# A change to a kernel

A Trainium2 kernel in raw Bass. Each change is traced through the code before it is run; then its result is given, and at the end why.

## The kernel

This version passes the check below. Parts that the changes do not touch are left out, as marked.

~~~python
from contextlib import ExitStack
import concourse.bass as bass
import numpy as np
from concourse import mybir
F32 = mybir.dt.float32
F32R = mybir.dt.float32r
BF16 = mybir.dt.bfloat16
ALU = mybir.AluOpType
ACT = mybir.ActivationFunctionType
AX = mybir.AxisListType.X
D = 128
B = 8
# ... lines 13 to 15 left out
T = NPATCH + 1
N = B * T
HALF = N // 2
HB = B // 2
H = 8
HD = D // H
VW = HD + 1
# ... lines 23 to 25 left out
PARTS = 32
# ... lines 27 to 53 left out
        self.layer, self.E, self.U, self.gated = layer, experts, unroll, gated
        self.cols = 3 * hidden if gated else 2 * hidden + hidden // D
        self.I = experts // unroll
        self.n0 = self.k0 = self.i0 = 0
        self.C = hidden // D
        self.F = 2 * hidden if gated else hidden
        self.S = 2 * self.C
# ... lines 61 to 69 left out
def tower(nc, patches, consts, sel_d, cols_d, mats_d, route_d, rows_eo, bias_rows,
          w_moe, b2_moe, out):
    ctx = ExitStack()
    with ctx:
# ... lines 74 to 78 left out
        def const(name, k=None, w=None):
            at, width = CONST_AT[name]
            if k is not None:
                at, width = at + k * w, w
            return cst[:, at:at + width]
# ... lines 84 to 97 left out
        qm = sb("qm", [D, H, N])
        vtok = sb("vtok", [T, B, H, VW])
        vtok2 = sb("vtok2", [T, 2, H, HD])
        ea = sb("ea", [T, 2, H, T])
        eb = sb("eb", [T, 2, H, T])
        eat = sb("eat", [T, 2, H, T])
        sm = sb("sm", [T, 2, 6, H])
        ytok = sb("ytok", [T, B, D])
        ktok = ytok
# ... lines 107 to 110 left out
        decay = sb("decay", [D, 2, T])
# ... lines 112 to 116 left out
        g1m = sb("g1m", [D, H])
# ... lines 118 to 124 left out
        gT = sb("gT", [64, N])
        stack = sb("stack", [D, 2, N], BF16)
        cb = sb("cb", [D, 2, N])
        ab = sb("ab", [D, 4, HALF])
        tb = sb("tb", [D, 2, HALF])
        gb = sb("gb", [D, 4, HALF])
        vs = sb("vs", [D, 2, N])
        identb = sb("identb", [D, D], BF16)
        def eb_of(b):
            return eb[:, b % 2] if b % 4 < 2 else vs[0:T, b % 2, :].rearrange("p (h n) -> p h n", h=H)
        aff = sb("aff", [TT, NT * 16])
        rings = [sb(f"w{m.layer}_sb", [D, m.U, m.cols]) for m in (MOES[0], MOES[2])]
        w_sb = [rings[0], rings[0], rings[1], rings[1]]
        xr = sb("xr", [D, 2, N], F32R)
# ... lines 139 to 144 stand in the diff
        def pair(k, rows=D):
            return ps[0:rows, 2 * k:2 * k + 2, 0:HALF]
        def two(ap):
            return ap.rearrange("p (a n) -> p a n", a=2)
        def img(ap):
            return ap.rearrange("p (b t) -> p b t", b=B)
        names = """ld_const ld_sel ld_col ld_mat0 ld_mat1 ld_route ld_patch ld_eo ld_bias ld_shared
        dve_chain
        noise_abs noise_root wn_ready emb_g emb_clamped emb_e emb_x emb_proj h_ready
        ln_centred ln_squared ln_var ln_log ln_rstd ln_out ln_post x_split pool_ready identb_ready
        a0_w a0_n a0_qa a0_max a0_inv a0_wsum a0_sq a0_ms a0_log a0_rinv a0_q a0_vF a0_vT a0_vtok a0_scores a0_ea_in a0_eb_in a0_ea a0_eb a0_eT a0_eat a0_v2
# ... lines 156 to 163 stand in the diff
        RT_E = {0: 1, 2: 2, 3: 2}
        RT_T = {0: 2, 1: 4, 2: 6, 3: 7}
        RT_READY = {0: 3, 1: 5, 2: 7, 3: 8}
        moe_done = sem("moe_done")
# ... lines 168 to 170 left out
        def wait(eng, s, value):
            if isinstance(value, int) and value <= 0:
                return
            eng.wait_ge(s, value)
        block = ctx.enter_context(nc.Block())
        def mat(name):
            return mats[:, MAT[name], :]
        def c_(name):
            return col[:, COL[name]:COL[name] + 1]
        @block.sync
        def _(sp):
            sp.dma_start(col[:, :], cols_d).then_inc(S["ld_col"], 16)
            sp.dma_start(eo_rows[:, :, :], rows_eo.rearrange("(o a) n -> o a n", o=1).broadcast_to([D, 2, D])).then_inc(S["ld_eo"], 16)
            sp.dma_start(mats[:, 0:MATS_FIRST, :], mats_d[:, 0:MATS_FIRST, :]).then_inc(S["ld_mat0"], 16)
            sp.dma_start(xp[:, :, :], patches).then_inc(S["ld_patch"], 16)
            sp.dma_start(cst[:, :], consts).then_inc(S["ld_const"], 16)
# ... lines 187 to 190 left out
            sp.dma_start(bias_bc[:, :], bias_rows.rearrange("(o n) -> o n", o=1).broadcast_to([D, 32])).then_inc(S["ld_bias"], 16)
            sp.dma_start(mats[:, MATS_FIRST:, :], mats_d[:, MATS_FIRST:, :]).then_inc(S["ld_mat1"], 16)
            for m in MOES:
                L = m.layer
                def load(i, u):
# ... lines 196 to 198 left out
                    if L > 0 and isinstance(i, int) and i == 0:
                        prev = MOES[L - 1]
                        sp.wait_ge(X["g_used"], prev.k0 + (prev.E - prev.U + u + 1) * prev.S)
                    if not (isinstance(i, int) and i == 0):
                        sp.wait_ge(X["g_used"], ((i - 1) * m.U + u + 1) * m.S + m.k0)
                    src = w_moe[L][e] if isinstance(e, int) else w_moe[L][bass.ds(e, 1)].rearrange("o p n -> p (o n)")
                    sp.dma_start(w_sb[L][:, u, 0:m.cols], src).then_inc(w_loaded[u], 16)
                if m.gated:
                    sp.dma_start(ws_sb[:, :], w_moe[L][0]).then_inc(S["ld_shared"], 16)
# ... lines 208 to 220 left out
        def _(pe):
            def mm(o, lhsT, rhs, start=True, stop=True, **kw):
                return nc.tensor.matmul(o, lhsT, rhs, start=start, stop=stop, **kw)
            def full(k, lhsT, src, start=True, stop=True):
                for a in range(2):
                    last = mm(ps[:, 2 * k + a, 0:HALF], lhsT, src[:, a * HALF:(a + 1) * HALF], start, stop)
                return last
            def halves(k, lhsT, src, ready):
                for a in range(2):
                    mm(ps[:, 2 * k + a, 0:HALF], lhsT, src[:, a * HALF:(a + 1) * HALF]).then_inc(ready, 1)
# ... lines 231 to 253 left out
            def to_tokens(src, banks, ready):
                for b in range(B):
                    last = nc.tensor.transpose(ps[0:T, banks + b // HB, (b % HB) * D:(b % HB + 1) * D],
                                               src[:, b * T:(b + 1) * T], const("ident"))
                last.then_inc(ready, 1)
# ... lines 259 to 266 left out
            def scores_ji(b, k, ready):
                for a in range(2):
                    last = mm(ps[0:T, 2 * k + a, 0:HALF].rearrange("p (h t) -> p h t", h=4), t[1][:, b * T:(b + 1) * T],
                              qm[:, 4 * a:4 * a + 4, b * T:(b + 1) * T])
                last.then_inc(ready, 1)
# ... lines 272 to 302 left out
            def to_features(done, ready):
                for b in range(B):
                    pe.wait_ge(done, b + 1)
                    last = nc.tensor.transpose(ps[:, b // HB, (b % HB) * T:(b % HB + 1) * T], ytok[:, b, :],
                                               const("ident")[0:T, 0:T])
                last.then_inc(ready, 1)
# ... lines 309 to 330 left out
            def experts(m, src):
                L = m.layer
# ... lines 333 to 386 left out
                if not m.gated:
                    if L == 0:
                        pe.wait_ge(S["ld_bias"], 4 * 16)
                    for a in range(2):
                        mm(ps[:, 6 + a, 0:HALF], b2_sb[L][:, :], gT[0:m.E, a * HALF:(a + 1) * HALF],
                           False, True).then_inc(moe_done, 1)
            def open_sum(m, src, res_src):
                full(3, const("ident"), res_src, True, False)
                if m.gated:
# ... lines 396 to 400 left out
                    for a in range(2):
                        pe.wait_ge(rt["shared_g"], a + 1)
                        mm(ps[:, 6 + a, 0:HALF], ws_sb[:, 2 * D:3 * D], gb[:, a, :], False, False).then_inc(rt["shared_h"], 1)
# ... lines 404 to 413 left out
            for k, name in enumerate(("a1q", "a1k", "a1v")):
                full((0, 1, 2)[k], mat(name), xn).then_inc(S["a1_qkv"], 1)
# ... lines 416 to 423 left out
            for b in range(B):
                last = mm(ps[:, b // HB, (b % HB) * T:(b % HB + 1) * T], kv[:, b, :], t[0][:, b * T:(b + 1) * T])
            last.then_inc(S["a1_o"], 1)
            pe.wait_ge(S["a1_orelu"], 1)
            full(1, mat("a1p"), t[3]).then_inc(S["a1_p"], 1)
            pe.wait_ge(S["a1_x1"], 1)
            for c in range(NFF1):
                if c == 3:
                    pe.wait_ge(S["a1_h1"], 1)
                full(c % 3, mat(f"a1f1_{c}"), t[5]).then_inc(S["a1_f1"], 1)
            for c in range(NFF1):
                pe.wait_ge(S["a1_h1"], c + 1)
                last = full(3, mat(f"a1f2_{c}"), h1[:, c, :], c == 0, c == NFF1 - 1)
# ... lines 437 to 442 left out
            pe.wait_ge(S["h_ready"], 10)
            ln(4, h)
# ... lines 445 to 470 stand in the diff
            ln(5, h)
            pe.wait_ge(S["ln_out"], 12)
            ln(6, xn)
            pe.wait_ge(S["ln_post"], 1)
            pe.wait_ge(S["h_ready"], 14)
            route(MOES[2], hx, h)
            experts(MOES[2], hx)
# ... lines 478 to 503 stand in the diff
            pe.wait_ge(S["ln_out"], 20)
            route(MOES[3], xn, h)
            experts(MOES[3], xn)
        @block.scalar
        def _(act):
            def fn(o, i, f, **kw):
                return nc.scalar.activation(o, i, f, **kw)
            eps_ln = const("eps")[:, 0:1]
            eps_rms = const("eps")[:, 1:2]
            def half(ap, a):
                return ap[:, a * HALF:(a + 1) * HALF]
            def ln(k):
                for a in range(2):
                    act.wait_ge(S["ln_centred"], 2 * k + a + 1)
                    fn(half(sq, a), ps[:, a, 0:HALF], ACT.Square).then_inc(S["ln_squared"], 1)
                for a in range(2):
                    act.wait_ge(S["ln_var"], 2 * k + a + 1)
                    fn(half(lnv, a), ps[:, 2 + a, 0:HALF], ACT.Ln, bias=eps_ln).then_inc(S["ln_log"], 1)
                for a in range(2):
                    act.wait_ge(S["ln_log"], 2 * k + a + 1)
                    fn(half(rstd, a), half(lnv, a), ACT.Exp, scale=-0.5).then_inc(S["ln_rstd"], 1)
# ... lines 525 to 533 left out
            act.wait_ge(S["ld_const"], 16)
            fn(bnst[:, 0, :], col[:, COL["bn_v_q"]:COL["bn_v_q"] + NBN], ACT.Sqrt, bias=eps_ln).then_inc(S["bn_std"], 1)
            nc.scalar.preload_act_table_set("natural_log_exp_and_others")
            act.wait_ge(S["emb_clamped"], 1)
            fn(t[2][:, 0:BANK], t[0][:, 0:BANK], ACT.Exp).then_inc(S["emb_e"], 1)
            fn(small[:, 4:5], c_("l3dl"), ACT.Exp, scale=-1.0).then_inc(S["a3_lam"], 1)
            act.wait_ge(S["a3_lnlam"], 1)
            fn(small[:, 6:7], small[:, 5:6], ACT.Ln).then_inc(S["a3_lam"], 1)
            act.wait_ge(S["a3_lnlam"], 2)
            fn(decay[:, 0, :], const("index"), ACT.Exp, scale=small[:, 6:7])
            fn(decay[:, 1, :], const("index"), ACT.Exp, scale=small[:, 7:8]).then_inc(S["a3_dec"], 1)
            ln(0)
            for a in range(2):
                act.wait_ge(S["a0_w"], a + 1)
                fn(half(sq, a), ps[:, 4 + a, 0:HALF], ACT.Square).then_inc(S["a0_sq"], 1)
            for a in range(2):
                act.wait_ge(S["a0_ms"], a + 1)
                fn(half(lnv, a), ps[:, 2 + a, 0:HALF], ACT.Ln, bias=eps_rms).then_inc(S["a0_log"], 1)
            for a in range(2):
                act.wait_ge(S["a0_log"], a + 1)
                fn(half(rstd, a), half(lnv, a), ACT.Exp, scale=-0.5).then_inc(S["a0_rinv"], 1)
            act.wait_ge(S["a0_n"], 1)
            fn(t[2][:, :], t[0][:, :], ACT.Identity, scale=c_("g3")).then_inc(S["a0_vF"], 1)
# ... lines 557 to 560 left out
            for b in range(-1, B):
                if 0 <= b:
                    act.wait_ge(S["a0_eT"], b + 1)
                    wait(act, S["a0_y"], b - 1)
                    fn(eat[:, b % 2].rearrange("p (a h) n -> p a (h n)", a=2), pair(2, T), ACT.Copy).then_inc(S["a0_eat"], 1)
                if b + 1 < B:
                    act.wait_ge(S["a0_ea_in"], b + 2)
                    fn(ea[:, (b + 1) % 2], ea[:, (b + 1) % 2], ACT.Exp).then_inc(S["a0_ea"], 1)
                    act.wait_ge(S["a0_eb_in"], b + 2)
                    fn(eb_of(b + 1), eb_of(b + 1), ACT.Exp).then_inc(S["a0_eb"], 1)
            act.wait_ge(S["a0_yT"], 1)
            fn(two(t[3][:, :]), pair(0), ACT.Copy).then_inc(S["a0_yF"], 1)
            def route(m):
                R = rt
                if m.gated:
# ... lines 576 to 578 left out
                    for a in range(2):
                        act.wait_ge(R["shared_h"], a + 1)
                        fn(ab[:, a, :], ps[:, 2 + 2 * a, 0:HALF], ACT.Silu).then_inc(R["shared_a"], 1)
                    return
                if m.layer != 1:
                    act.wait_ge(R["d"], RT_E[m.layer])
                    n = NT * 9 if m.layer == 0 else NT
                    fn(r_s[:, 4, 0:n], r_s[:, 3, 0:n], ACT.Exp).then_inc(R["e"], 1)
                act.wait_ge(R["gT"], RT_T[m.layer])
                fn(gT[0:m.E, 0:4 * TT], ps[0:m.E, 2, 0:4 * TT], ACT.Copy)
                fn(gT[0:m.E, 4 * TT:N], ps[0:m.E, 3, 0:N - 4 * TT], ACT.Copy).then_inc(R["ready"], 1)
            def experts(m, func):
                L = m.layer
                def body(i):
                    for u in range(m.U):
# ... lines 594 to 597 left out
                        fn(two(cb[:, u % 2, :]), pair(2), ACT.Copy).then_inc(X["cb_ready"], 1)
                        for s in range(m.S):
                            k = n * m.S + s + m.k0
                            act.wait_ge(X["h_ready"], k + 1)
                            wait(act, X["g_ready"], k - 3)
                            if m.gated:
                                fn(ab[:, s, :], ps[:, 2 * s, 0:HALF], func).then_inc(X["a_ready"], 1)
                            else:
                                at = 2 * m.C * D + s // 2
                                bias = w_sb[L][:, u, at:at + 1]
                                fn(ab[:, s % 4, :], ps[:, s % 4, 0:HALF], func, bias=bias).then_inc(X["a_ready"], 1)
# ... lines 609 to 620 left out
            for k in range(3):
                act.wait_ge(S["a1_qkv"], k + 1)
                last = bn(two(t[k][:, :]), pair(k), k)
            last.then_inc(S["a1_v"], 1)
            act.wait_ge(S["a1_tr"], 2)
            fn(vtok1[:, :, :].rearrange("p (a b) n -> p a (b n)", a=2), ps[0:T, 2:4, :], ACT.Copy).then_inc(S["a1_tok"], 1)
            act.wait_ge(S["a1_o"], 1)
            fn(two(t[3][:, :]), pair(0), ACT.Relu).then_inc(S["a1_orelu"], 1)
            act.wait_ge(S["a1_p"], 1)
            bn(two(t[4][:, :]), pair(1), 3).then_inc(S["a1_prelu"], 1)
            for c in range(NFF1):
                act.wait_ge(S["a1_f1"], c + 1)
                bn(two(h1[:, c, :]), pair(c % 3), 5 + c).then_inc(S["a1_h1"], 1)
            act.wait_ge(S["a1_f2"], 1)
            bn(two(t[6][:, :]), pair(3), 4).then_inc(S["a1_y"], 1)
# ... lines 636 to 640 left out
            act.wait_ge(S["a2_qkv"], 1)
            fn(two(t[0][:, :]), pair(0), ACT.Sigmoid, bias=c_("l2bq")).then_inc(S["a2_in"], 1)
            act.wait_ge(S["a2_qkv"], 2)
# ... lines 644 to 649 stand in the diff
            act.wait_ge(S["a2_einp"], 1)
            fn(t[6][:, :], t[6][:, :], ACT.Exp).then_inc(S["a2_e"], 1)
            for d in range(1, H):
                act.wait_ge(S["a2_vs"], d)
                wait(act, S["a2_t"], d - 1)
                fn(two(vs[:, d % 2, :]), pair(3), ACT.Copy).then_inc(S["a2_vse"], 1)
            ln(5)
            ln(6)
            route(MOES[2])
            nc.scalar.preload_act_table_set("gelu_and_others")
# ... lines 660 to 674 stand in the diff
            route(MOES[3])
            experts(MOES[3], ACT.Silu)
        @block.vector
        def _(dve):
            V = nc.vector
            chain = [0]
            def link(ins):
                chain[0] += 1
                ins.then_inc(S["dve_chain"], 1)
                dve.wait_ge(S["dve_chain"], chain[0])
            def bc(ap, *shape):
                return ap.broadcast_to(list(shape))
            def half(ap, a):
                return ap[:, a * HALF:(a + 1) * HALF]
            def per_img(cols_):
                return bc(cols_.unsqueeze(2), D, B, T)
            def pair4(k, rows=D):
                return ps[0:rows, 2 * k:2 * k + 2, 0:HALF].rearrange("p a (b t) -> p a b t", b=HB)
            def img4(ap):
                return ap.rearrange("p (a b t) -> p a b t", a=2, b=HB)
            def ln(k, o=None):
                for a in range(2):
                    dve.wait_ge(S["ln_rstd"], 2 * k + a + 1)
                    V.tensor_tensor((xn if o is None else o)[:, a * HALF:(a + 1) * HALF], ps[:, a, 0:HALF],
                                    rstd[:, a * HALF:(a + 1) * HALF], ALU.mult).then_inc(S["ln_out"], 1)
# ... lines 700 to 728 left out
            dve.wait_ge(S["ld_const"], 16)
            V.scalar_tensor_tensor(img(h[:, :])[:, :, 1:T], ps[:, 2, :].rearrange("p (b t) -> p b t", b=B), c_("b3"),
                                   bc(const("pos").unsqueeze(1), D, B, NPATCH), ALU.add, ALU.add).then_inc(S["h_ready"], 2)
            V.tensor_tensor(mat("a0qT"), mat("a0qT"), mat("a0dT"), ALU.add)
            V.tensor_tensor(mat("a0q"), mat("a0q"), mat("a0d"), ALU.add).then_inc(S["a0_wsum"], 1)
            link(V.tensor_scalar(g1m[:, :], const("headmask"), c_("g1"), 1.0 / HD ** 0.5, ALU.mult, ALU.mult))
            V.tensor_copy(identb[:, :], const("ident")).then_inc(S["identb_ready"], 1)
            dve.wait_ge(S["a3_lam"], 1)
            link(V.tensor_scalar(small[:, 4:5], small[:, 4:5], 1.0, None, ALU.add))
            link(V.reciprocal(small[:, 4:5], small[:, 4:5]))
            V.tensor_scalar(small[:, 5:6], small[:, 4:5], 0.01, 0.99, ALU.mult, ALU.add).then_inc(S["a3_lnlam"], 1)
            dve.wait_ge(S["a3_lam"], 2)
            V.tensor_scalar(small[:, 7:8], small[:, 6:7], -1.0, None, ALU.mult).then_inc(S["a3_lnlam"], 1)
# ... lines 742 to 762 left out
            def value_rows(ready, done):
                dve.wait_ge(ready, 1)
                for a in range(2):
                    last = V.tensor_copy(vtok[:, a * HB:(a + 1) * HB, :, 0:HD].rearrange("p b h d -> p (b h) d"),
                                         ps[0:T, a, :].rearrange("p (n d) -> p n d", d=HD))
                last.then_inc(done, 1)
# ... lines 769 to 782 left out
            def y_rows(b, eps, extra, ready, done):
                dve.wait_ge(ready, b + 1)
                rows = ps[0:T, 6 + b % 2, 0:H * VW].rearrange("p (h d) -> p h d", h=H)
                den = rows[:, :, HD:VW]
                r = sm[:, b % 2, 4, :]
                yb = ytok[:, b, :].rearrange("p (h d) -> p h d", h=H)
                if eps:
                    link(V.tensor_scalar(sm[:, b % 2, 5, :].unsqueeze(2), den, eps, None, ALU.add))
                    den = sm[:, b % 2, 5, :].unsqueeze(2)
                link(V.reciprocal(r.unsqueeze(2), den))
                last = V.tensor_tensor(yb, rows[:, :, 0:HD], bc(r.unsqueeze(2), T, H, HD), ALU.mult)
                if extra:
                    link(last)
                    last = V.tensor_tensor(ytok[:, b, :], ytok[:, b, :], ps[0:T, 6 + b % 2, H * VW:H * VW + D], ALU.add)
                last.then_inc(done, 1)
# ... lines 798 to 818 left out
            def route(m):
# ... lines 820 to 841 left out
                if m.gated:
                    for a in range(2):
                        dve.wait_ge(R["shared_a"], a + 1)
                        V.tensor_tensor(gb[:, a, :], ab[:, a, :], ps[:, 3 + 2 * a, 0:HALF], ALU.mult).then_inc(R["shared_g"], 1)
# ... lines 846 to 856 left out
                if m.layer in (0, 2):
                    V.tensor_tensor(r_s[:, 3, 0:rows], r_s[:, 1, 0:rows], r_s[:, 0, 0:rows], ALU.subtract).then_inc(R["d"], 1)
# ... lines 859 to 866 left out
                    else:
                        link(V.tensor_tensor(re(r_oh[3]), re(r_oh[0]), re(r_oh[1]), ALU.add))
                        g4 = r_oh[3][:, 0:n].rearrange("p (k r e) -> p k r e", k=NT, e=8)
                        for k in range(NT):
                            last = V.tensor_tensor(gates[:, k, :].rearrange("p (g e) -> p g e", g=8), g4[:, k, 1:9, :],
                                                   bc(g4[:, k, 0, :].unsqueeze(2), TT, 8, 8), ALU.mult)
                        link(last)
                elif m.layer == 1:
                    link(V.tensor_copy(gates[:, :, 0:E], re(r_oh[0])))
                else:
# ... lines 877 to 881 left out
                    link(V.reciprocal(r_s[:, 4, 0:rows], r_s[:, 3, 0:rows]))
                    link(V.tensor_tensor(gates[:, :, 0:E], re(r_oh[0]), along(r_s[:, 4, 0:rows]), ALU.mult))
                w = min(m.E, PARTS)
                for g in range(m.groups):
                    src, r = gates[:, :, g * PARTS:g * PARTS + w], res[:, :, g * PARTS:g * PARTS + w]
                    for j in range(3):
                        cpy = V.tensor_copy(parts[:, :, g, j, 0:w], src if j == 0 else r)
                        if j < 2:
                            link(cpy)
                            link(V.tensor_tensor(r, src if j == 0 else r, parts[:, :, g, j, 0:w], ALU.subtract))
                cpy.then_inc(R["parts"], 1)
                dve.wait_ge(R["gT"], RT_T[m.layer])
                for g in range(m.groups):
# ... lines 895 to 907 stand in the diff
                    for u in range(m.U):
# ... lines 909 to 918 stand in the diff
                                dve.wait_ge(X["cb_ready"], n + 1 + m.n0)
                            if m.gated:
                                dve.wait_ge(X["h_ready"], k + 1)
                                wait(dve, X["g_ready"], k - 1)
                                V.tensor_tensor(tb[:, s, :], cb_a, ps[:, 2 * s + 1, 0:HALF], ALU.mult).then_inc(X["t_ready"], 1)
                                dve.wait_ge(X["t_ready"], k - m.k0 + 1)
                            dve.wait_ge(X["a_ready"], k + 1)
# ... lines 926 to 932 stand in the diff
                        body(i, False)
                body(m.I - 1, True)
                for a in range(2):
                    if m.gated:
                        dve.wait_ge(X["g_used"], m.k0 + m.E * m.S - 1 + a)
                    else:
                        dve.wait_ge(moe_done, 2 * L + a + 1)
                    V.tensor_copy(half(h, a), ps[:, 6 + a, 0:HALF]).then_inc(S["h_ready"], 1)
# ... lines 941 to 946 left out
            V.tensor_copy(ktok[:, :, :].rearrange("p (a b) n -> p a (b n)", a=2), ps[0:T, 0:2, :]).then_inc(S["a1_tok"], 1)
            dve.wait_ge(S["a1_kv"], 1)
            V.tensor_tensor(kv[:, :, :], ps[:, 4:6, :].rearrange("p a (b n) -> p (a b) n", n=D),
                            bc(const("blk_kv").unsqueeze(1), D, B, D), ALU.mult).then_inc(S["a1_kvm"], 1)
# ... lines 951 to 961 left out
            q, k_, v = t[0], t[1], t[2]
            dve.wait_ge(S["a2_in"], 1)
            link(V.tensor_reduce(sums[:, 0, :], img(q[:, :]), AX, ALU.add))
            dve.wait_ge(S["a2_in"], 2)
# ... lines 966 to 979 stand in the diff
            link(V.tensor_reduce(sums[:, 4, :].rearrange("p (a b) -> p a b", a=2), pair4(3), AX, ALU.max))
            V.tensor_tensor(img4(t[6][:, :]), pair4(3),
# ... lines 982 to 987 stand in the diff
            link(V.tensor_reduce(sums[:, 5, :], img(t[6][:, :]), AX, ALU.add))
            link(V.reciprocal(sums[:, 6, :], sums[:, 5, :]))
# ... lines 990 to 995 stand in the diff
                    wait(dve, S["a2_A"], d)
                    V.tensor_tensor(two(t[3 + (d + 1) % 2][:, :]), two(q[:, :]), pair(0), ALU.mult).then_inc(S["a2_qk"], 1)
                dve.wait_ge(S["a2_A"], d + 1)
                if d == 0:
                    V.tensor_tensor(two(t[5][:, :]), two(v[:, :]), pair(1), ALU.mult).then_inc(S["a2_t"], 1)
                else:
                    dve.wait_ge(S["a2_vse"], d)
                    wait(dve, S["a2_acc"], d - 2)
                    V.tensor_tensor(two(t[7 + d % 2][:, :]), two(vs[:, d % 2, :]), pair(1), ALU.mult).then_inc(S["a2_t"], 1)
            dve.wait_ge(S["a2_acc"], H - 1)
            V.tensor_tensor(t[5][:, :], t[5][:, :], t[9][:, :], ALU.mult).then_inc(S["a2_r"], 1)
            for a in range(2):
                dve.wait_ge(S["a2_out"], a + 1)
                V.scalar_tensor_tensor(half(h, a), ps[:, 4 + a, 0:HALF], c_("l2bo"), half(h, a),
# ... lines 1010 to 1015 left out
            V.tensor_scalar(hx[:, :], hx[:, :], c_("l2g"), c_("l2b"), ALU.mult, ALU.add).then_inc(S["ln_post"], 1)
            split_x(hx, 2)
# ... lines 1018 to 1046 stand in the diff
            V.tensor_tensor(h[:, :], h[:, :], t[5][:, :], ALU.add).then_inc(S["h_ready"], 2)
            ln(9)
            split_x(xn, 3)
# ... lines 1050 to 1052 left out
        def _(pool):
            nc.gpsimd.memset(parts[:, :, :, :, :], 0.0)
            nc.gpsimd.memset(vtok[:, :, :, :], 1.0).then_inc(S["pool_ready"], 1)
            pool.wait_ge(S["a0_vtok"], 1)
            for b in range(B):
                pool.wait_ge(S["a0_inv"], b + 1)
# ... lines 1059 to 1068 stand in the diff
    def put(name, a):
        at, w = CONST_AT[name]
        c[:a.shape[0], at:at + a.shape[1]] = a
    put("ident", np.eye(D))
    put("mean", np.full((D, D), 1.0 / D))
    put("centre", np.eye(D) - 1.0 / D)
    put("blk_mean", blk / HD)
    put("blk_one", blk)
    put("blk_kv", blk * 0.125)
    put("headmask", np.kron(np.eye(H), np.ones((HD, 1))))
    put("rev", np.tile(16.0 - np.arange(16), (D, 1)))
    put("index", np.tile(np.arange(T, dtype=np.float64), (D, 1)))
    put("causal", np.triu(np.ones((T, T))))
# ... lines 1082 to 1084 left out
    put("perm", np.concatenate([np.kron(np.roll(np.eye(H), d, axis=0), np.eye(HD)) for d in range(1, H)], axis=1))
# ... lines 1086 to 1090 left out
def kernel(**inputs):
# ... lines 1092 to 1117 left out
    col.update(l2bo=x["L2_attn_b_out"], l2g=x["L2_ffn_ln_g"], l2b=x["L2_ffn_ln_b"], l3bo=x["L3_attn_b_out"],
               l3dl=np.repeat(x["L3_attn_decay_logits"], HD), l3g=x["L3_attn_ln_g"], l3b=x["L3_attn_ln_b"])
    mat = {"w3": x["L0_tok_W3_w"].T, "a0qT": x["L0_attn_qkv_w"].T, "a0dT": x["L0_attn_delta_w"].T,
# ... lines 1121 to 1160 left out
~~~

## The check

Each version is built for the chip and then run in the instruction-level simulator with its race detector on. The run must end, and the outputs must be finite and agree with the reference within bounds. A version can fail by a data race, a semaphore race, a deadlock, NaN or inf, wrong values, a read of memory that it has not written, or a refusal by the build. The simulator fills memory that was never written with NaN and refuses most reads of bytes that still belong to an earlier tile. The race detector takes semaphore waits and drains, with what follows from them, as order. Queue order serves between TensorE's matmuls and transposes, except in the row-tile case below; on another engine it does not order a compute instruction's write after an earlier compute instruction's read, whatever the distance. It also counts as data races, when nothing orders them, two engines on one PSUM bank and 32-partition quadrant, reads included; two matmuls from different row tiles of one tiling mode into one bank and quadrant; and two Pool instructions in which different Q7 cores both read or both write the same 16 partitions, the cores being counted from each operand's start partition. A wait on an engine's compute instruction covers its earlier compute instructions. Most reads of SBUF or PSUM bytes last written under another tensor's name are refused, padding included.

## Change 1, to the kernel above

~~~diff
--- before.py
+++ after.py
@@ -139,6 +139,14 @@
         wr = sb("wr", [D, 2, 2, max(m.F for m in MOES)], F32R)
         ws_sb = sb("ws_sb", [D, 384])
         b2_sb = [sb(f"b2_{m.layer}", [m.E, D]) for m in MOES[:3]]
+        wr_flat = wr[:, :, :, :].rearrange("p a b n -> p (a b n)")
+        perm_r = wr_flat[:, 0:7 * D]
+        vr = wr_flat[:, 7 * D:7 * D + 2 * N].rearrange("p (a n) -> p a n", a=2)
+        vmask = [tile.rearrange("p a h n -> p (a h n)")[:, 0:H * D] for tile in (eat[:, :, :, :], eb[:, :, :, :])]
+        vmask += [tile[0:T, :, :].rearrange("p a n -> p (a n)")[:, 0:H * D] for tile in (vs, cb)]
+        vmask = [tile.rearrange("p (h n) -> p h n", h=H) for tile in vmask]
+        rin = eat[:, 0].rearrange("p h t -> p (h t)")[:, 0:2 * B * H].rearrange("p (k b h) -> p k b h", k=2, b=B)
+        rin_full = [tile[:, :, :, :].rearrange("p a h n -> p (a h n)")[:, 0:B * D].rearrange("p (b n) -> p b n", b=B) for tile in (ea, eb)]
         ps = ctx.enter_context(nc.psum_tensor("ps", [D, 8, BANK], F32))
         def psb(bank):
             return ps[:, bank, :].bitcast(BF16)
@@ -156,8 +164,8 @@
         a0_y a0_ytok a0_yT a0_yF a0_out
         bn_std bn_ready a1_qkv a1_v a1_tr a1_tok a1_kv a1_kvm a1_o a1_orelu a1_p a1_prelu a1_x1
         a1_f1 a1_h1 a1_f2 a1_y
-        a2_qkv a2_in a2_prod a2_io a2_prod2 a2_hats a2_sig a2_einp a2_e a2_ks a2_qk a2_A a2_vw a2_vs a2_vse a2_t a2_acc a2_r a2_out
-        a3_qkv a3_v a3_lam a3_lnlam a3_dec a3_min a3_exp a3_qk a3_vT a3_vtok a3_scores a3_att a3_y a3_ytok a3_yT a3_yF a3_out a3_z
+        a2_qkv a2_in a2_prod a2_io a2_rin a2_rin_i a2_rin_o a2_ri a2_rI a2_ksplit a2_vsplit a2_perm a2_prod2 a2_hats a2_sig a2_einp a2_e a2_ks a2_qk a2_A a2_vw a2_vs a2_vse a2_t a2_acc a2_r a2_out
+        a3_qkv a3_v a3_lam a3_lnlam a3_dec a3_max a3_exp a3_q a3_qk a3_qa a3_zero a3_vm a3_kT a3_ktok a3_kcum a3_qkc a3_den a3_vT a3_scores a3_att a3_y a3_yF a3_out a3_z
         stored""".split()
         S = {n: sem(n) for n in names}
         rt = {n: sem(f"route_{n}") for n in ("logits", "aff", "d", "e", "parts", "gT", "ready", "shared_h", "shared_a", "shared_g")}
@@ -445,26 +453,41 @@
             pe.wait_ge(S["ln_out"], 10)
             for k, name in enumerate(("a2q", "a2k", "a2v")):
                 full(k, mat(name), xn).then_inc(S["a2_qkv"], 1)
-            pe.wait_ge(S["a2_prod"], 1)
-            full(0, const("blk_one"), t[3]).then_inc(S["a2_io"], 1)
-            pe.wait_ge(S["a2_prod"], 2)
-            full(1, const("blk_one"), t[4]).then_inc(S["a2_io"], 1)
+            for j in range(2):
+                pe.wait_ge(S["a2_prod"], j + 1)
+                for b in range(B):
+                    last = mm(ps[0:T, 6, (j * B + b) * H:(j * B + b + 1) * H], t[3 + j][:, b * T:(b + 1) * T], const("headmask"))
+            last.then_inc(S["a2_io"], 1)
+            for j in (1, 0):
+                pe.wait_ge(S["a2_rin_o" if j else "a2_rin_i"], 1)
+                for b in range(B):
+                    last = mm(ps[:, 2 * j + b // HB, (b % HB) * T:(b % HB + 1) * T],
+                              rin_full[j][:, b, :], const("ident")[0:T, 0:T])
+                last.then_inc(S["a2_ri"], 1)
             pe.wait_ge(S["a2_prod2"], 1)
             pe.wait_ge(S["a2_in"], 3)
             full(2, const("blk_one"), t[3]).then_inc(S["a2_hats"], 1)
             pe.wait_ge(S["a2_prod2"], 2)
             full(3, const("blk_one"), t[4]).then_inc(S["a2_hats"], 1)
-            pe.wait_ge(S["a2_vw"], 1)
-            for dlt in range(H):
-                if dlt:
-                    P = const("perm", dlt - 1, D)
-                    pe.wait_ge(S["a2_qk"], dlt)
-                    full(0, P, t[1]).then_inc(S["a2_ks"], 1)
-                    wait(pe, S["a2_vse"], dlt - 1)
-                    full(3, P, t[2]).then_inc(S["a2_vs"], 1)
+            def shifted(k, d, src):
+                for a in range(2):
+                    for j in range(2):
+                        last = mm(ps[:, 2 * k + a, 0:HALF], perm_r[:, (d - 1) * D:d * D], src[:, j, a * HALF:(a + 1) * HALF], j == 0, j == 1)
+                return last
+            pe.wait_ge(S["a2_qk"], 1)
+            full(1, const("blk_one"), t[3]).then_inc(S["a2_A"], 1)
+            pe.wait_ge(S["a2_ksplit"], 2)
+            pe.wait_ge(S["a2_perm"], 1)
+            shifted(0, 1, xr).then_inc(S["a2_ks"], 1)
+            for dlt in range(1, H):
+                pe.wait_ge(S["a2_vsplit"], 2)
+                wait(pe, S["a2_vse"], dlt - 1)
+                shifted(3, dlt, vr).then_inc(S["a2_vs"], 1)
                 pe.wait_ge(S["a2_qk"], dlt + 1)
-                wait(pe, S["a2_t"], dlt)
+                pe.wait_ge(S["a2_t"], dlt)
                 full(1, const("blk_one"), t[3 + dlt % 2]).then_inc(S["a2_A"], 1)
+                if dlt + 1 < H:
+                    shifted(0, dlt + 1, xr).then_inc(S["a2_ks"], 1)
             pe.wait_ge(S["a2_r"], 1)
             halves(2, mat("a2o"), t[5], S["a2_out"])
             pe.wait_ge(S["h_ready"], 12)
@@ -478,26 +501,43 @@
             pe.wait_ge(S["h_ready"], 16)
             ln(7, h)
             pe.wait_ge(S["ln_out"], 16)
-            for k, name in enumerate(("a3q", "a3k", "a3v")):
+            for k, name in ((1, "a3k"), (0, "a3q"), (2, "a3v")):
                 full(k, mat(name), xn).then_inc(S["a3_qkv"], 1)
             pe.wait_ge(S["a3_v"], 1)
-            pe.wait_ge(S["a3_qk"], 1)
+            pe.wait_ge(S["a3_exp"], 2)
+            pe.wait_ge(S["a3_max"], 2)
             to_tokens(t[2], 0, S["a3_vT"])
-            pe.wait_ge(S["a3_vtok"], 1)
-            scores_ji(0, 1, S["a3_scores"])
+            def scores3(b):
+                if b in (0, HB):
+                    pe.wait_ge(S["a3_qk"], b // HB + 1)
+                    pe.wait_ge(S["a3_qa"], b // HB + 1)
+                wait(pe, S["a3_att"], b - 1)
+                scores_ji(b, 1 + b % 2, S["a3_scores"])
+            scores3(0)
             for b in range(B):
                 if b + 1 < B:
-                    wait(pe, S["a3_att"], b)
-                    scores_ji(b + 1, 1 + (b + 1) % 2, S["a3_scores"])
+                    scores3(b + 1)
                 pe.wait_ge(S["a3_att"], b + 1)
-                wait(pe, S["a3_ytok"], b - 1)
+                pe.wait_ge(S["a3_vm"], b + 1)
                 for hh in range(H):
-                    last = mm(ps[0:T, 6 + b % 2, hh * VW:(hh + 1) * VW], ea[:, b % 2, hh, :], vtok[:, b, hh, :])
+                    last = mm(ps[:, 6 + b // HB, (b % HB) * T:(b % HB + 1) * T], vmask[b % 4][:, hh, :], ea[:, b % 2, hh, :],
+                              hh == 0, hh == H - 1)
                 last.then_inc(S["a3_y"], 1)
-            to_features(S["a3_ytok"], S["a3_yT"])
-            pe.wait_ge(S["a3_yF"], 1)
-            full(2, mat("a3o"), t[3]).then_inc(S["a3_out"], 1)
-            pe.wait_ge(S["a3_z"], 1)
+                if b == 4:
+                    pe.wait_ge(S["a3_vm"], B)
+                    to_tokens(t[1], 0, S["a3_kT"])
+                elif b == 5:
+                    pe.wait_ge(S["a3_ktok"], 1)
+                    for c in range(B):
+                        last = mm(ps[:, c // HB, (c % HB) * T:(c % HB + 1) * T], ktok[:, c, :], const("causal")[0:T, :])
+                    last.then_inc(S["a3_kcum"], 1)
+                elif b == 6:
+                    pe.wait_ge(S["a3_qkc"], 1)
+                    full(0, const("blk_one"), t[4]).then_inc(S["a3_den"], 1)
+            for a in range(2):
+                pe.wait_ge(S["a3_yF"], a + 1)
+                mm(ps[:, 4 + a, 0:HALF], mat("a3o"), t[3][:, a * HALF:(a + 1) * HALF]).then_inc(S["a3_out"], 1)
+            pe.wait_ge(S["a3_z"], 2)
             ln(8, t[4])
             pe.wait_ge(S["h_ready"], 18)
             ln(9, h)
@@ -644,6 +684,11 @@
             fn(two(t[1][:, :]), pair(1), ACT.Sigmoid, bias=c_("l2bk")).then_inc(S["a2_in"], 1)
             act.wait_ge(S["a2_qkv"], 3)
             fn(two(t[2][:, :]), pair(2), ACT.Identity, bias=c_("l2bv")).then_inc(S["a2_in"], 1)
+            act.wait_ge(S["a2_rin"], 1)
+            fn(rin_full[0].rearrange("p b (h d) -> p (b h) d", h=H),
+               rin[:, 0].rearrange("p b h -> p (b h)").unsqueeze(2).broadcast_to([T, B * H, HD]), ACT.Copy).then_inc(S["a2_rin_i"], 1)
+            act.wait_ge(S["a2_ri"], 2)
+            fn(two(t[5][:, :]), pair(0), ACT.Copy).then_inc(S["a2_rI"], 1)
             act.wait_ge(S["a2_hats"], 1)
             fn(two(t[9][:, :]), pair(2), ACT.Sigmoid).then_inc(S["a2_sig"], 1)
             nc.scalar.preload_act_table_set("natural_log_exp_and_others")
@@ -660,15 +705,32 @@
             experts(MOES[2], ACT.Gelu)
             nc.scalar.preload_act_table_set("natural_log_exp_and_others")
             ln(7)
+            for k, name in ((1, "l3bk"), (0, "l3bq")):
+                act.wait_ge(S["a3_qkv"], {1: 1, 0: 2}[k])
+                fn(two(t[k][:, :]), pair(k), ACT.Exp, bias=c_(name)).then_inc(S["a3_exp"], 1)
             act.wait_ge(S["a3_qkv"], 3)
             fn(two(t[2][:, :]), pair(2), ACT.Identity, bias=c_("l3bv")).then_inc(S["a3_v"], 1)
-            for k in range(2):
-                act.wait_ge(S["a3_min"], k + 1)
-                fn(t[k][:, :], t[k][:, :], ACT.Exp).then_inc(S["a3_exp"], 1)
-            act.wait_ge(S["a3_yT"], 1)
-            fn(two(t[3][:, :]), pair(0), ACT.Copy).then_inc(S["a3_yF"], 1)
-            act.wait_ge(S["a3_out"], 1)
-            fn(two(t[4][:, :]), pair(2), ACT.Identity, bias=c_("l3bo")).then_inc(S["a3_z"], 1)
+            def masked_values(b):
+                fn(vmask[b % 4].rearrange("p h (g d) -> p (h g) d", d=HD)[:, 0:H * H:H + 1, :],
+                   ps[0:T, b // HB, (b % HB) * D:(b % HB + 1) * D].rearrange("p (h d) -> p h d", h=H), ACT.Copy).then_inc(S["a3_vm"], 1)
+            for a in range(2):
+                act.wait_ge(S["a3_q"], a + 1)
+                for hh in range(H // 2, H):
+                    last = fn(half(qm[:, hh, :], a), half(t[0], a), ACT.Identity, scale=const("headmask")[:, hh:hh + 1])
+                last.then_inc(S["a3_qa"], 1)
+                if a == 0:
+                    act.wait_ge(S["a3_vT"], 1)
+                    act.wait_ge(S["a3_zero"], 1)
+                    for b in range(4):
+                        masked_values(b)
+            for b in range(4, B):
+                act.wait_ge(S["a3_y"], b - 3)
+                masked_values(b)
+            act.wait_ge(S["a3_kT"], 1)
+            fn(ktok[:, :, :].rearrange("p (a b) n -> p a (b n)", a=2), ps[0:T, 0:2, :], ACT.Copy).then_inc(S["a3_ktok"], 1)
+            for a in range(2):
+                act.wait_ge(S["a3_out"], a + 1)
+                fn(half(t[4], a), ps[:, 4 + a, 0:HALF], ACT.Identity, bias=c_("l3bo")).then_inc(S["a3_z"], 1)
             ln(8)
             ln(9)
             nc.scalar.preload_act_table_set("sigmoid_and_others")
@@ -895,13 +957,16 @@
                     V.tensor_copy(stack[:, g, :], psb(4 + g)[:, 0:N]).then_inc(R["ready"], 1)
             def experts(m):
                 L = m.layer
-                def split(i, u):
+                def split_high(i, u):
                     n = i * m.U + u
-                    w, hi, lo = w_sb[L][:, u, 0:m.F], wr[:, u % 2, 0, 0:m.F], wr[:, u % 2, 1, 0:m.F]
+                    w, hi = w_sb[L][:, u, 0:m.F], wr[:, u % 2, 0, 0:m.F]
                     dve.wait_ge(w_loaded[u], (i + 1 + m.i0) * 16)
                     if not (isinstance(n, int) and n < 2):
                         dve.wait_ge(X["h_ready"], (n - 1) * m.S + m.k0)
                     V.tensor_copy(hi, w).then_inc(X["w_split_hi"], 1)
+                def split_low(i, u):
+                    n = i * m.U + u
+                    w, hi, lo = w_sb[L][:, u, 0:m.F], wr[:, u % 2, 0, 0:m.F], wr[:, u % 2, 1, 0:m.F]
                     dve.wait_ge(X["w_split_hi"], n + 1 + m.n0)
                     V.tensor_tensor(lo, w, hi.bitcast(F32), ALU.subtract).then_inc(X["w_split"], 1)
                 def body(i, final):
@@ -909,10 +974,11 @@
                         n = i * m.U + u
                         for s in range(m.S):
                             k = n * m.S + s + m.k0
-                            if s == 1 and u + 1 < m.U:
-                                split(i, u + 1)
-                            elif s == 1 and not final:
-                                split(i + 1, 0)
+                            following = (i, u + 1) if u + 1 < m.U else (i + 1, 0)
+                            if s == 1 and not (final and u + 1 == m.U):
+                                split_high(*following)
+                            if s == (1 if m.gated else 2) and not (final and u + 1 == m.U):
+                                split_low(*following)
                             a = s % 2
                             cb_a = cb[:, u % 2, a * HALF:(a + 1) * HALF]
                             if s == 0:
@@ -926,7 +992,8 @@
                             wait(dve, X["g_used"], k - 3)
                             V.tensor_tensor(gb[:, s % 4, :], ab[:, s % 4, :], tb[:, s, :] if m.gated else cb_a,
                                             ALU.mult).then_inc(X["g_ready"], 1)
-                split(0, 0)
+                split_high(0, 0)
+                split_low(0, 0)
                 body(0, False)
                 if m.I > 2:
                     with dve.Fori(1, m.I - 1) as i:
@@ -966,14 +1033,20 @@
             link(V.tensor_reduce(sums[:, 1, :], img(k_[:, :]), AX, ALU.add))
             V.tensor_tensor(img(t[3][:, :]), img(q[:, :]), per_img(sums[:, 1, :]), ALU.mult).then_inc(S["a2_prod"], 1)
             V.tensor_tensor(img(t[4][:, :]), img(k_[:, :]), per_img(sums[:, 0, :]), ALU.mult).then_inc(S["a2_prod"], 1)
+            V.tensor_copy(xr[:, 0, :], k_[:, :]).then_inc(S["a2_ksplit"], 1)
             dve.wait_ge(S["a2_io"], 1)
-            link(V.reciprocal(two(t[5][:, :]), pair(0)))
-            dve.wait_ge(S["a2_io"], 2)
-            link(V.reciprocal(two(t[6][:, :]), pair(1)))
-            link(V.tensor_tensor(t[7][:, :], k_[:, :], t[6][:, :], ALU.mult))
+            V.reciprocal(rin.rearrange("p k b h -> p (k b h)"), ps[0:T, 6, 0:2 * B * H]).then_inc(S["a2_rin"], 1)
+            dve.wait_ge(S["a2_rin"], 1)
+            V.tensor_copy(rin_full[1].rearrange("p b (h d) -> p (b h) d", h=H),
+                          bc(rin[:, 1].rearrange("p b h -> p (b h)").unsqueeze(2), T, B * H, HD)).then_inc(S["a2_rin_o"], 1)
+            dve.wait_ge(S["a2_ksplit"], 1)
+            V.tensor_tensor(xr[:, 1, :], k_[:, :], xr[:, 0, :].bitcast(F32), ALU.subtract).then_inc(S["a2_ksplit"], 1)
+            dve.wait_ge(S["a2_ri"], 1)
+            link(V.tensor_tensor(two(t[7][:, :]), two(k_[:, :]), pair(1), ALU.mult))
             link(V.tensor_reduce(sums[:, 2, :], img(t[7][:, :]), AX, ALU.add))
             V.tensor_tensor(img(t[3][:, :]), img(q[:, :]), per_img(sums[:, 2, :]), ALU.mult).then_inc(S["a2_prod2"], 1)
-            link(V.tensor_tensor(t[8][:, :], q[:, :], t[5][:, :], ALU.mult))
+            dve.wait_ge(S["a2_ri"], 2)
+            link(V.tensor_tensor(two(t[8][:, :]), two(q[:, :]), pair(0), ALU.mult))
             link(V.tensor_reduce(sums[:, 3, :], img(t[8][:, :]), AX, ALU.add))
             V.tensor_tensor(img(t[4][:, :]), img(k_[:, :]), per_img(sums[:, 3, :]), ALU.mult).then_inc(S["a2_prod2"], 1)
             dve.wait_ge(S["a2_hats"], 2)
@@ -982,6 +1055,7 @@
                             bc(sums[:, 4, :].rearrange("p (a b) -> p a b", a=2).unsqueeze(3), D, 2, HB, T),
                             ALU.subtract).then_inc(S["a2_einp"], 1)
             dve.wait_ge(S["a2_sig"], 1)
+            dve.wait_ge(S["a2_rI"], 1)
             link(V.tensor_tensor(t[9][:, :], t[9][:, :], t[5][:, :], ALU.mult))
             V.tensor_tensor(t[3][:, :], q[:, :], k_[:, :], ALU.mult).then_inc(S["a2_qk"], 1)
             dve.wait_ge(S["a2_e"], 1)
@@ -990,6 +1064,9 @@
             link(V.tensor_tensor(v[:, :], v[:, :], t[6][:, :], ALU.mult))
             V.tensor_tensor(img(v[:, :]), img(v[:, :]), per_img(sums[:, 6, :]), ALU.mult).then_inc(S["a2_vw"], 1)
             dve.wait_ge(S["a2_vw"], 1)
+            V.tensor_copy(vr[:, 0, :], v[:, :]).then_inc(S["a2_vsplit"], 1)
+            dve.wait_ge(S["a2_vsplit"], 1)
+            V.tensor_tensor(vr[:, 1, :], v[:, :], vr[:, 0, :].bitcast(F32), ALU.subtract).then_inc(S["a2_vsplit"], 1)
             for d in range(H):
                 if d + 1 < H:
                     dve.wait_ge(S["a2_ks"], d + 1)
@@ -1018,29 +1095,38 @@
             route(MOES[2])
             experts(MOES[2])
             ln(7)
-            for k, name in enumerate(("l3bq", "l3bk")):
-                dve.wait_ge(S["a3_qkv"], k + 1)
-                V.tensor_scalar(two(t[k][:, :]), pair(k), c_(name), 0.0, ALU.add, ALU.min).then_inc(S["a3_min"], 1)
-                link(V.tensor_scalar(two(t[3 + k][:, :]), pair(k), c_(name), 0.0, ALU.add, ALU.max))
-            for k in (1, 0):
-                dve.wait_ge(S["a3_exp"], k + 1)
-                link(V.tensor_tensor(t[k][:, :], t[k][:, :], t[3 + k][:, :], ALU.add))
-                link(V.tensor_tensor(img(t[k][:, :]), img(t[k][:, :]), bc(decay[:, k, :].unsqueeze(1), D, B, T), ALU.mult))
-            for hh in range(H):
-                last = V.tensor_scalar(qm[:, hh, :], t[0][:, :], const("headmask")[:, hh:hh + 1], None, ALU.mult)
-            last.then_inc(S["a3_qk"], 1)
-            value_rows(S["a3_vT"], S["a3_vtok"])
-            def mask(b):
+            for k, name in ((1, "l3bk"), (0, "l3bq")):
+                dve.wait_ge(S["a3_qkv"], {1: 1, 0: 2}[k])
+                V.tensor_scalar(two(t[3 + k][:, :]), pair(k), c_(name), 0.0, ALU.add, ALU.max).then_inc(S["a3_max"], 1)
+            dve.wait_ge(S["a3_max"], 2)
+            dve.wait_ge(S["a3_exp"], 1)
+            link(V.scalar_tensor_tensor(t[1][:, :], t[1][:, :], 1.0, t[4][:, :], ALU.min, ALU.add))
+            V.tensor_tensor(img(t[1][:, :]), img(t[1][:, :]), bc(decay[:, 1, :].unsqueeze(1), D, B, T), ALU.mult)
+            dve.wait_ge(S["a3_exp"], 2)
+            link(V.scalar_tensor_tensor(t[0][:, :], t[0][:, :], 1.0, t[3][:, :], ALU.min, ALU.add))
+            for a in range(2):
+                V.tensor_tensor(half(t[0], a).rearrange("p (b t) -> p b t", b=HB), half(t[0], a).rearrange("p (b t) -> p b t", b=HB),
+                                bc(decay[:, 0, :].unsqueeze(1), D, HB, T), ALU.mult).then_inc(S["a3_q"], 1)
+            for a in range(2):
+                dve.wait_ge(S["a3_q"], a + 1)
+                for hh in range(H // 2):
+                    last = V.tensor_scalar(half(qm[:, hh, :], a), half(t[0], a), const("headmask")[:, hh:hh + 1], None, ALU.mult)
+                last.then_inc(S["a3_qk"], 1)
+            for b in range(B):
                 dve.wait_ge(S["a3_scores"], b + 1)
                 wait(dve, S["a3_y"], b - 1)
                 V.tensor_tensor(ea[:, b % 2].rearrange("p (a h) n -> p (a h) n", a=2).rearrange("p (a h) n -> p a h n", a=2),
                                 pair4(1 + b % 2, T), bc(const("causal")[0:T, :].unsqueeze(1).unsqueeze(1), T, 2, HB, T),
                                 ALU.mult).then_inc(S["a3_att"], 1)
-            mask(0)
-            for b in range(B):
-                if b + 1 < B:
-                    mask(b + 1)
-                y_rows(b, 1e-6, False, S["a3_y"], S["a3_ytok"])
+                if b == 6:
+                    dve.wait_ge(S["a3_kcum"], 1)
+                    V.tensor_tensor(two(t[4][:, :]), two(t[0][:, :]), pair(0), ALU.mult).then_inc(S["a3_qkc"], 1)
+            dve.wait_ge(S["a3_den"], 1)
+            link(V.tensor_scalar(two(t[5][:, :]), pair(0), 1e-6, None, ALU.add))
+            for a in range(2):
+                link(V.reciprocal(half(t[5], a), half(t[5], a)))
+                dve.wait_ge(S["a3_y"], B)
+                V.tensor_tensor(half(t[3], a), half(t[5], a), ps[:, 6 + a, 0:HALF], ALU.mult).then_inc(S["a3_yF"], 1)
             ln(8, t[5])
             dve.wait_ge(S["ln_out"], 18)
             link(V.tensor_scalar(t[5][:, :], t[5][:, :], c_("l3g"), c_("l3b"), ALU.mult, ALU.add))
@@ -1059,10 +1145,18 @@
                 wait(pool, S["a0_y"], b - 1)
                 nc.gpsimd.tensor_tensor(vtok2[:, b % 2], vtok[:, b, :, 0:HD],
                                         sm[:, b % 2, 3, :].unsqueeze(2).broadcast_to([T, H, HD]), ALU.mult).then_inc(S["a0_v2"], 1)
+            pool.wait_ge(S["ld_const"], 16)
+            pool.wait_ge(moe_done, 4)
+            nc.gpsimd.tensor_copy(perm_r, const("perm")).then_inc(S["a2_perm"], 1)
             for d in range(1, H):
                 pool.wait_ge(S["a2_t"], d + 1)
                 wait(pool, S["a2_acc"], d - 1)
                 nc.gpsimd.tensor_tensor(t[5][:, :], t[5][:, :], t[7 + d % 2][:, :], ALU.add).then_inc(S["a2_acc"], 1)
+            pool.wait_ge(S["a2_t"], H)
+            pool.wait_ge(moe_done, 6)
+            for tile in vmask:
+                last = nc.gpsimd.memset(tile, 0.0)
+            last.then_inc(S["a3_zero"], 1)
 def constants():
     blk = np.kron(np.eye(H), np.ones((HD, HD)))
     c = np.zeros((D, CONST_W), np.float32)
~~~

### Trace

1. Hunks in order.
 - Views: `wr_flat`, `perm_r`, `vr` over wr; `vmask` over eat, eb, vs, cb; `rin` over eat; `rin_full` over ea and eb. New semaphore names.
 - PE a2: io sums go to bank 6, transposed reciprocals to banks 2,3 then 0,1; the shifts become split F32R matmuls on perm_r, xr and vr.
 - PE a3: k first, masked-value matmuls into banks 6,7, a denominator through banks 0,1.
 - ACT a2: a copy into `rin_full[0]` and a copy of pair(0) into t[5].
 - ACT a3: Exp straight from PSUM, half the qm masks, masked values, ktok, output by halves.
 - DVE experts: split cut into high and low.
 - DVE a2: reciprocals through rin, hi/lo splits of k and v.
 - DVE a3: max from PSUM, then min-and-add, per-half decay, the new denominator.
 - Pool: perm copy and four memsets.

2. Sizes. The embedding line maps a 512-column bank to B=8 images of NPATCH, so NPATCH=64, T=65, N=520, HALF=260. eat, eb, ea flatten to 2*8*65=1040 per partition; 0:1024 fits, as it does in vs and cb (2*520). rin takes 2*8*8=128 of the 520 in `eat[:, 0]`. perm_r plus vr take 896+1040=1936 elements of wr; wr holds 4*max F, and the hidden sizes are in left-out lines, so that fit is not settled here.

3. PE a2 io. `mm(ps[0:T, 6, (j * B + b) * H:...], t[3 + j][...], const("headmask"))` has K=128, M=65, N=8; columns 0..127 of bank 6. Each is its own group, and `first_mm` clears bits, not data, so earlier columns survive. Was bank 6 free? The layer-1 result was read out by DVE into h before `h_ready` 10, which PE waited on. Closed. The last matmul increments a2_io once, and DVE waits for 1.

4. rin. DVE writes it from bank 6 and increments a2_rin; DVE and ACT both wait for 1 and expand it into eb and ea. PE j=1 waits on a2_rin_o and writes `ps[:, 2 + b // 4, ...]`, banks 2,3, making a2_ri 1. PE j=0 waits on a2_rin_i and writes banks 0,1, making a2_ri 2. Each matmul transposes [65,128] into [128,65], with row (h,d) holding 1/sum for head h. Are banks 0..3 free of the qkv reads? a2_prod comes after DVE's `dve.wait_ge(S["a2_in"], 2)`, which covers both ACT reads. Closed.

5. Who reads banks 0,1 after a2_ri 2? ACT: `act.wait_ge(S["a2_ri"], 2)` then `fn(two(t[5][:, :]), pair(0), ACT.Copy).then_inc(S["a2_rI"], 1)`. DVE: `dve.wait_ge(S["a2_ri"], 2)` then `link(V.tensor_tensor(two(t[8][:, :]), two(q[:, :]), pair(0), ALU.mult))`. Both cover all 128 partitions of banks 0 and 1.
 Does anything put one before the other? DVE waits on a2_rI only later, after a2_hats 2 and a2_sig, just before t[9] is multiplied by t[5]; the t[8] read precedes that wait. ACT waits on no DVE increment between a2_rin 1 and its copy; a2_rin came well before the t[8] product. Neither direction is ordered. The Trainium skill's PSUM page says ScalarE reading with VectorE reading on one bank and quadrant raises PSUM_COLLISION, with wrong data for the readers; the check counts reads too. This is a bank conflict.

6. Could DVE's preceding work save it? DVE between a2_ri 1 and 2 does t[7], a reduce and a product. That is only duration. A race detector based on waits gives no credit for it.

7. Same question for a3. ACT: `act.wait_ge(S["a3_qkv"], {1: 1, 0: 2}[k])`, then Exp from pair(k). DVE: `dve.wait_ge(S["a3_qkv"], {1: 1, 0: 2}[k])`, then max from pair(k). For k=1 both wake at a3_qkv 1 and read banks 2,3; for k=0 both wake at 2 and read banks 0,1. DVE waits on a3_exp only after both max reads, and ACT waits on no a3_max. This is a second unordered pair. The removed code read these banks with DVE alone.

8. a2 shift loop. dlt=1: vsplit 2, a2_vs 1, then a2_qk 2, which needs a2_ks 1, already issued. DVE d=0 waits a2_ks 1 and a2_A 1, makes a2_t 1; PE then makes A 2 and ks 2. Last trip dlt=7: qk 8 and t 7 come from DVE d=6; no ks 8 is issued, and DVE d=7 skips it. No deadlock. The shift into banks 0,1 follows a2_qk 1, which follows DVE's a2_rI wait, so ACT's read is finished.

9. wr reuse. Pool writes perm_r after moe_done 4, when layers 0 and 1 are done on PE. DVE's next wr write is `split_high(0, 0)` of layer 2, after a2_out, hence after PE waited on a2_perm and read perm_r. Both halves of vr are written before `a2_vsplit` 2. Closed.

10. vmask. Pool memsets after a2_t 8 and moe_done 6; layer 2's last matmuls followed every g_ready, so the cb reads are over, and a2_t 8 covers vs. ACT fills b=0..3 after a3_zero 1. For b=4, a3_y 1 frees slot 0; for b=7, a3_y 4 frees slot 3. PE waits on a3_vm b+1. Closed.

11. a3 tail. At b=4 PE waits for a3_vm 8; ACT b=7 needs only a3_y 4, made at b=3. kT, ktok, kcum, qkc, den follow in a line: DVE issues qkc after att 7, which needs only scores 7 and y 5; PE at b=6 waits on it after y 7. No cycle. t[4] is rewritten by ACT after a3_out, which follows yF and den. Closed.

12. split_low at s=2 for ungated layers precedes the next expert, and waits on w_split_hi n+1. Its ordering closes, given S above 2; S is in left-out lines.

13. Weighing: steps 5 and 7 are unordered accesses by two engines to one bank and quadrant on every schedule; a2 is reached first. The wr size is an unseen build question. The forecast is a race report at banks 0,1 in a2, between ACT's copy to t[5] and DVE's product into t[8].

Verdict before the run: it fails with a data race (chance of passing: 4 in 100).

### Result

The version failed with a data race.

~~~text
PsumBankConflict: PSUM bank conflict (core 0): Activation READ(ps) and the earlier DVE READ(ps) both use PSUM bank 0, partitions 0-31, and nothing orders them: the earlier instruction is DVE instruction #637 and engine Activation is only synchronized with DVE instructions through #632.
Prior Instruction I-4600 : DVE TensorTensor wait:S[a2_ri]>=2 out=[dt.float32@t8_set:[[520, 128], [1, 520]]] in=[dt.float32@t0_set:[[520, 128], [1, 520]], dt.float32@ps_set:[[4096, 128], [512, 2], [1, 260]]] op=AluOpType.mult  update:S[dve_chain]++1
Current Instruction I-3214 : ACT Activation wait:S[a2_ri]>=2 out=[dt.float32@t5_set:[[520, 128], [1, 520]]] in=[dt.float32@ps_set:[[4096, 128], [512, 2], [1, 260]], 0, 1, 0] func=ActivationFunctionType.Copy  update:S[a2_rI]++1
~~~

## Trying a fix

Step 5 found it: I-3214 is ACT's copy to t[5], I-4600 (DVE #637) the t[8] product, both on bank 0; Activation knows DVE only through #632. Step 7's a3 pair is alike. Each DVE read needs a wait on ACT's read; ACT never waits on those DVE reads.

~~~diff
--- before.py
+++ after.py
@@ -1047,4 +1047,5 @@
             V.tensor_tensor(img(t[3][:, :]), img(q[:, :]), per_img(sums[:, 2, :]), ALU.mult).then_inc(S["a2_prod2"], 1)
             dve.wait_ge(S["a2_ri"], 2)
+            dve.wait_ge(S["a2_rI"], 1)
             link(V.tensor_tensor(two(t[8][:, :]), two(q[:, :]), pair(0), ALU.mult))
             link(V.tensor_reduce(sums[:, 3, :], img(t[8][:, :]), AX, ALU.add))
@@ -1098,4 +1099,5 @@
             for k, name in ((1, "l3bk"), (0, "l3bq")):
                 dve.wait_ge(S["a3_qkv"], {1: 1, 0: 2}[k])
+                dve.wait_ge(S["a3_exp"], {1: 1, 0: 2}[k])
                 V.tensor_scalar(two(t[3 + k][:, :]), pair(k), c_(name), 0.0, ALU.add, ALU.max).then_inc(S["a3_max"], 1)
             dve.wait_ge(S["a3_max"], 2)
~~~

The t[8] product now follows ACT's `a2_rI`, and each max read follows the Exp of the same banks. ACT reaches both increments without needing the DVE work behind the new waits, so no cycle appears. No increment or memory is added, so counts and space stay as they were. The remaining risk is a second fault in the long a3 or expert sections that the first stop hid, partly in lines left out; the printed orders there close. Chance of passing: 85 in 100.

The patched version passed the check.

The run confirms that the patched version passes; it was not run on a chip. Both pairs are now ordered, a cure that gives up the overlap of the two engines' reads. No run tested the a3 hunk alone. "ACT never waits on those DVE reads" is false: `act.wait_ge(S["a2_einp"], 1)` does, after ACT's own copy. "Each DVE read needs a wait" is too strict: ordering ACT after DVE would also serve.

## Why change 1 failed

The deciding rule is that two engines' reads of one bank and quadrant need an order. It comes from the stated check and the Trainium skill's PSUM page. Before the change, DVE alone read banks 0 to 3 in both places, for its reciprocals in a2 and for its `ALU.min` and `ALU.max` in a3.

A chip would be harmed if the reads overlap. The shared semaphore does not show that they would, since in a2 DVE still has the t[7] product, the reduce and the t[3] product to run after `a2_ri` 1 (not run). The page measured the collision error and wrong reader data for ScalarE-read with VectorE-read.

The trace in hindsight. Step 5 decided it. Step 7's second pair was real in the code though not reported, and the patched version orders it.

Step 9 is false in "DVE's next wr write is `split_high(0, 0)` of layer 2". The next are the two `vr` writes in a2, at elements 896 to 1935 of `wr_flat`. They are disjoint from `perm_r`, so its closure holds.

Step 5's "ACT waits on no DVE increment between a2_rin 1 and its copy" holds only for direct waits. `a2_ri` also carries `a2_rin_o`, still short of the t[8] product.

Step 12's "S is in left-out lines" is not exact: `self.S = 2 * self.C` and `self.C = hidden // D` are printed, and only the hidden sizes are left out. Steps 2 and 12 rested on those sizes. The patched version keeps those lines, which settles the wr fit and the absence of a deadlock in the simulator.

To carry over. When a change lets both ScalarE and VectorE access one PSUM bank and 32-partition quadrant, reads included, check that one access is ordered after the other's completion, in either direction, directly or through other engines. A shared wait on a TensorE semaphore does not by itself order the two.
